# A change to a kernel

A Trainium2 kernel in Tile. Each change is traced through the code before it is run; then its result is given, and at the end why.

## The inputs

The reference program's inputs, by name, type and shape:

~~~text
x: float32 [32, 64, 512]
cond_2048: float32 [32, 512]
L0_cond_W_ih: float32 [512, 1536]
L0_cond_W_hh: float32 [512, 1536]
L0_cond_b_ih: float32 [1536]
L0_cond_b_hh: float32 [1536]
L0_attn_gamma: float32 [512]
L0_attn_Wq: float32 [512, 2048]
L0_attn_Wkv: float32 [512, 256]
L0_attn_Wo: float32 [2048, 512]
L0_cond2_coupling: float32 [512, 512]
L0_cond2_bias: float32 [512]
L0_ffn_w_gate: float32 [1408, 512]
L0_ffn_w_up: float32 [1408, 512]
L0_ffn_w_down: float32 [512, 1408]
L0_ffn_up_reorder_index: int32 [512]
L0_ffn_down_reorder_index: int32 [1408]
~~~

## The kernel

This version passes the check below. Parts that the changes do not touch are left out, as marked.

~~~python
from contextlib import ExitStack
import concourse.bass as bass
import concourse.tile as tile
from concourse import mybir
from concourse._compat import with_exitstack
F16 = mybir.dt.float16
F32 = mybir.dt.float32
I32 = mybir.dt.int32
AF = mybir.ActivationFunctionType
ALU = mybir.AluOpType
AX = mybir.AxisListType
PSUM = bass.MemoryType.PSUM
DRAM = bass.MemoryType.DRAM
P = 128
NB = 32
TB = 8
NT = NB * TB
D = 512
KC = D // P
H = 16
FF = 1408
FC = FF // P
WS = 256.0
IWS = 1.0 / WS
DT, EPS_F, ALPHA, BETA, CLAMP = 0.01, 0.08, 0.7, 0.8, 20.0
EXPO = 0x7F800000
FLOOR8 = 2.0**-6
ROUND8 = 1.5 * 2.0**20
@with_exitstack
def fused(ctx: ExitStack, tc: tile.TileContext, x, cond, wih, whh, bih, bhh, gamma,
          wq, wkv, wo, coup, fbias, wg, wu, wdt, uidx, didx, cos, sin, mask, ident, out, T=64):
    nc = tc.nc
    V, S, G, PE, SY = nc.vector, nc.scalar, nc.gpsimd, nc.tensor, nc.sync
    NBLK = T // TB
    a_half = 0.5 * DT
    kS = a_half * IWS
    per = ctx.enter_context(tc.tile_pool(name="per", bufs=1))
    dram = ctx.enter_context(tc.tile_pool(name="dram", bufs=1, space=DRAM))
    psr = ctx.enter_context(tc.tile_pool(name="psr", bufs=1, space=PSUM))
    psb = ctx.enter_context(tc.tile_pool(name="psb", bufs=3, space=PSUM))
    def bank(name, shape=(P, 512), dt=F32):
        return psb.tile(list(shape), dt, tag="bank", name=name)
    id32 = per.tile([P, P], F32, name="id32")
    id16 = per.tile([P, P], F16, name="id16")
    avg = per.tile([P, P], F32, name="avg")
    ones = per.tile([P, P], F32, name="ones")
    nhalf = per.tile([P, 2], F32, name="nhalf")
    cos_s = per.tile([P, T], F32, name="cos_s")
    sin_s = per.tile([P, T], F32, name="sin_s")
    mask_s = per.tile([P, 64], F32, name="mask_s")
    gam = per.tile([P, KC], F32, name="gam")
    gam_s = per.tile([P, KC], F32, name="gam_s")
    def constants():
        SY.dma_start(id32, ident)
        S.copy(id16, id32)
        V.memset(avg, 1.0 / D)
        V.memset(ones, 1.0)
        G.memset(nhalf, -0.5)
        SY.dma_start(cos_s, cos)
        SY.dma_start(sin_s, sin)
        SY.dma_start(mask_s, mask)
        SY.dma_start(gam, gamma)
        V.tensor_scalar(gam_s, gam, WS, None, ALU.mult)
    xn_d = [dram.tile([P, 2, KC, NT], F16, name=f"xn_d{n}") for n in range(NBLK)]
    x1_d = [dram.tile([P, KC, NT], F32, name=f"x1_d{n}") for n in range(NBLK)]
    wq_d = [dram.tile([P, KC, 2, P], F16, name=f"wq_d{h}") for h in range(H)]
    wgu_d = dram.tile([P, KC, 2, FF], F16, name="wgu_d")
    wdn_d = dram.tile([P, FC, D], F16, name="wdn_d")
    wsc = per.tile([P, 3, FC], F32, name="wsc")
    wsd = per.tile([P, KC], F32, name="wsd")
    umask = per.tile([P, KC], F32, name="umask")
    wkv_s = per.tile([P, KC, 2, 2 * P], F16, name="wkv_s")
    cpl = per.tile([P, KC, 2, D], F16, name="cpl")
    def split_w(pool, dst, src, width, scale, bufs=3):
        for c0 in range(0, width, 1024):
            w = min(1024, width - c0)
            st = pool.tile([P, 1024], F32, tag="wst", name="wst", bufs=bufs)
            SY.dma_start(st[:, :w], src[:, c0:c0 + w])
            hi, lo = dst[:, 0, c0:c0 + w], dst[:, 1, c0:c0 + w]
            S.activation(hi, st[:, :w], AF.Copy, scale=scale)
            V.scalar_tensor_tensor(lo, st[:, :w], scale, hi, ALU.mult, ALU.subtract)
    def quant(y, tmp, dst, e1, e2):
        V.tensor_scalar(tmp.bitcast(I32), y.bitcast(I32), EXPO, None, ALU.bitwise_and)
        V.tensor_scalar(tmp, tmp, FLOOR8, ROUND8, ALU.max, ALU.mult)
        e1.tensor_tensor(y, y, tmp, ALU.add)
        e2.tensor_tensor(dst, y, tmp, ALU.subtract)
    stA1, stA2 = ExitStack(), ExitStack()
    pa = stA2.enter_context(tc.tile_pool(name="pa", bufs=1, side="right"))
    px = stA1.enter_context(tc.tile_pool(name="px", bufs=1))
    wih_s = px.tile([P, KC, 2, 3 * D], F16, name="wih_s")
    whh_s = pa.tile([P, KC, 2, 3 * D], F16, name="whh_s")
    brow = pa.tile([1, 4, D], F32, name="brow")
    SY.dma_start(brow[:, 0:3, :], bih.rearrange("(o g d) -> o g d", o=1, g=3))
    brow2 = pa.tile([1, 3, D], F32, name="brow2")
    SY.dma_start(brow2, bhh.rearrange("(o g d) -> o g d", o=1, g=3))
    V.tensor_tensor(brow[:, 0:2, :], brow[:, 0:2, :], brow2[:, 0:2, :], ALU.add)
    V.tensor_copy(brow[:, 3, :], brow2[:, 2, :])
    bhl = pa.tile([2, 4, D], F16, name="bhl")
    blo = pa.tile([1, 4, D], F16, name="blo")
    V.tensor_scalar(bhl[0:1], brow, WS, None, ALU.mult)
    V.scalar_tensor_tensor(blo, brow, WS, bhl[0:1], ALU.mult, ALU.subtract)
    SY.dma_start(bhl[1:2], blo)
    one2 = pa.tile([2, P], F16, name="one2")
    V.memset(one2, 1.0)
    h0 = pa.tile([P, KC, NB], F32, name="h0")
    SY.dma_start(h0, cond.rearrange("(k p) b -> p k b", p=P))
    def load_x(n):
        xt = px.tile([P, KC, NT], F32, tag="xt", name="xt", bufs=1)
        SY.dma_start(xt, x[:, n * TB:(n + 1) * TB, :].rearrange("(k p) t b -> p k (t b)", p=P))
        xs = px.tile([P, KC, 2, NT], F16, tag="xs", name="xs", bufs=1)
        for k in range(KC):
            S.copy(xs[:, k, 0, :], xt[:, k, :])
            G.tensor_tensor(xs[:, k, 1, :], xt[:, k, :], xs[:, k, 0, :], ALU.subtract)
        return xs
    ST = 2 * NB
    def gates_in(q, xs):
        t0 = (q % 4) * ST
        pr = psr.tile([P, KC, 2, 2, NB], F32, tag=f"r{q % 2}", name="pr")
        pz = psr.tile([P, KC, 2, 2, NB], F32, tag=f"r{2 + q % 2}", name="pz")
        pn = bank("ps_gi", (P, KC, ST))
        for g, out in ((0, lambda m: pr[:, m, :, 0, :]), (2, lambda m: pn[:, m, :]), (1, lambda m: pz[:, m, :, 0, :])):
            for m in range(KC):
                c = (g * KC + m) * P
                PE.matmul(out(m), bhl[:, g, m * P:(m + 1) * P], one2[:, :ST],
                          start=(m == 0), stop=False, skip_group_check=True)
                for k in range(KC):
                    for i, (wl, xl) in enumerate(((0, 0), (1, 0), (0, 1))):
                        PE.matmul(out(m), wih_s[:, k, wl, c:c + P], xs[:, k, xl, t0:t0 + ST],
                                  start=False, stop=(m == KC - 1 and k == KC - 1 and i == 2), skip_group_check=True)
        gn = pa.tile([P, KC, ST], F32, tag="gn", name="gn", bufs=2)
        S.copy(gn, pn)
        return pr, pz, gn
    def rec_mm(out, w, mbase, hh, part, start=False):
        for m in range(KC):
            c = (mbase + m) * P
            for k in range(KC):
                if part == 0:
                    PE.matmul(out(m)[:, 1, :], w[:, k, 1, c:c + P], hh[:, k, 0, :],
                              start=(start and m == 0 and k == 0), stop=False, skip_group_check=True)
                else:
                    PE.matmul(out(m), w[:, k, 0, c:c + P], hh[:, k, :, :],
                              start=False, stop=(m == KC - 1 and k == KC - 1), skip_group_check=True)
    def gru_step(gates, hprev, hh, hs, i):
        def t4(tag, bufs=1):
            return pa.tile([P, KC, NB], F32, tag=tag, name=tag, bufs=bufs)
        pr, pz, gn = gates
        j = i % 2
        pn = psr.tile([P, KC, 2, NB], F32, tag="r4", name="pn")
        def rr(m):
            return pr[:, m, j, :, :]
        def zz(m):
            return pz[:, m, j, :, :]
        def nn_(m):
            return pn[:, m, :, :]
        for m in range(KC):
            PE.matmul(pn[:, m, 0, :], bhl[:, 3, m * P:(m + 1) * P], one2[:, :NB],
                      start=(m == 0), stop=False, skip_group_check=True)
        rec_mm(rr, whh_s, 0, hh, 0)
        rec_mm(rr, whh_s, 0, hh, 1)
        rec_mm(nn_, whh_s, 8, hh, 0)
        rec_mm(nn_, whh_s, 8, hh, 1)
        rec_mm(zz, whh_s, 4, hh, 0)
        rec_mm(zz, whh_s, 4, hh, 1)
        tr = t4("g_tr")
        r = t4("g_r")
        V.tensor_reduce(r, pr[:, :, j, :, :].rearrange("p m h b -> p m b h"), AX.X, ALU.add)
        S.activation(tr, r, AF.Tanh, scale=0.5 * IWS)
        hn = t4("g_hn")
        V.tensor_reduce(hn, pn.rearrange("p m h b -> p m b h"), AX.X, ALU.add)
        V.scalar_tensor_tensor(hn, tr, 1.0, hn, ALU.add, ALU.mult)
        V.scalar_tensor_tensor(hn, hn, 0.5, gn[:, :, j * NB:(j + 1) * NB], ALU.mult, ALU.add)
        nn = t4("g_n")
        S.activation(nn, hn, AF.Tanh, scale=IWS)
        z = t4("g_z")
        V.tensor_reduce(z, pz[:, :, j, :, :].rearrange("p m h b -> p m b h"), AX.X, ALU.add)
        tz = t4("g_tz")
        S.activation(tz, z, AF.Tanh, scale=0.5 * IWS)
        d5 = t4("g_d")
        V.tensor_tensor(d5, hprev, nn, ALU.subtract)
        e = t4("g_e")
        V.scalar_tensor_tensor(e, tz, 1.0, d5, ALU.add, ALU.mult)
        hh2 = pa.tile([P, KC, 2, NB], F16, tag="hh", name="hh", bufs=2)
        V.scalar_tensor_tensor(hh2[:, :, 0, :], e, 0.5, nn, ALU.mult, ALU.add)
        hnew = hs[:, :, i, :]
        V.scalar_tensor_tensor(hnew, e, 0.5, nn, ALU.mult, ALU.add)
        V.tensor_tensor(hh2[:, :, 1, :], hnew, hh2[:, :, 0, :], ALU.subtract)
        return hnew, hh2
    def norm(n, hs):
        h2 = hs.rearrange("p k t b -> p k (t b)")
        def t1(tag):
            return pa.tile([P, NT], F32, tag=tag, name=tag, bufs=1)
        s = t1("l_s")
        G.tensor_tensor(s, h2[:, 0, :], h2[:, 1, :], ALU.add)
        G.tensor_tensor(s, s, h2[:, 2, :], ALU.add)
        G.tensor_tensor(s, s, h2[:, 3, :], ALU.add)
        pm = bank("ps_m", (P, 2, NT))
        PE.matmul(pm[:, 0, :], avg, s, start=True, stop=True)
        xc = pa.tile([P, KC, NT], F32, tag="l_xc", name="l_xc", bufs=1)
        for k in range(KC):
            V.tensor_tensor(xc[:, k, :], h2[:, k, :], pm[:, 0, :], ALU.subtract)
        s = t1("l_s")
        S.activation(s, xc[:, 0, :], AF.Square)
        for k in range(1, KC):
            sq = t1("l_sq")
            S.activation(sq, xc[:, k, :], AF.Square)
            G.tensor_tensor(s, s, sq, ALU.add)
        pv = bank("ps_v", (P, 2))
        for j in range(2):
            PE.matmul(pv[:, j:j + 1], s[:, j * P:(j + 1) * P], avg[:, 0:1], start=True, stop=True)
        va = pa.tile([P, 2], F32, tag="l_v", name="l_v", bufs=1)
        V.tensor_scalar(va, pv, 1e-5, None, ALU.add)
        G.tensor_tensor(va, va, nhalf, ALU.pow)
        dg = pa.tile([P, 2, P], F32, tag="l_sq", name="l_dg", bufs=1)
        for j in range(2):
            V.tensor_scalar(dg[:, j, :], id32, va[:, j:j + 1], None, ALU.mult)
        pb_ = bank("ps_rs", (P, NT))
        PE.matmul(pb_, ones, dg.rearrange("p j m -> p (j m)"), start=True, stop=True)
        xn = pa.tile([P, 2, KC, NT], F16, tag="xn", name="xn", bufs=1)
        for k in range(KC):
            V.tensor_tensor(xc[:, k, :], xc[:, k, :], pb_, ALU.mult)
            src = xc[:, k, :].rearrange("p (t b) -> p b t", b=NB)
            hi = xn[:, 0, k, :].rearrange("p (b t) -> p b t", b=NB)
            lo = xn[:, 1, k, :].rearrange("p (b t) -> p b t", b=NB)
            S.copy(hi, src)
            G.tensor_tensor(lo, src, hi, ALU.subtract)
        SY.dma_start(xn_d[n], xn)
    def ffn_prep(pp):
        d32 = didx.bitcast(I32)
        dix = pp.tile([P, FC, 2], I32, name="dix")
        G.dma_start(dix, d32.rearrange("(c p w) -> p c w", p=P, w=2))
        ddx = pp.tile([P, FC, 2], I32, name="ddx")
# ... lines 232 to 234 left out
        uix = pp.tile([P, KC, 2], I32, name="uix")
        G.dma_start(uix, uidx.bitcast(I32).rearrange("(c p w) -> p c w", p=P, w=2))
        uf = pp.tile([P, KC], F32, name="uf")
        V.tensor_copy(uf, uix[:, :, 0])
        io = pp.tile([P, D], F32, tag="tm", name="io", bufs=2)
        G.iota(io, [[1, D]], base=0, channel_multiplier=0, allow_small_or_imprecise_dtypes=True)
        oh = pp.tile([P, KC, D], F16, tag="wst", name="oh", bufs=3)
        for c in range(KC):
            V.tensor_scalar(oh[:, c, :], io, uf[:, c:c + 1], None, ALU.is_equal)
        one16 = pp.tile([P, P], F16, name="one16")
# ... lines 245 to 248 left out
        cnt = pp.tile([P, D], F32, name="cnt")
        V.tensor_copy(cnt, pc)
        msk = pp.tile([P, D], F32, name="msk")
# ... lines 252 to 259 left out
        for c in range(FC):
            for s, w in enumerate((wg, wu)):
                wt = pp.tile([P, D], F32, tag="wt", name="wt", bufs=2)
                G.indirect_dma_start(wt, None, w, bass.IndirectOffsetOnAxis(ap=ddx[:, c, 0:1], axis=0))
                tm = pp.tile([P, D], F32, tag="tm", name="tm", bufs=2)
                G.tensor_tensor(tm, wt, msk, ALU.mult)
                am = pp.tile([P, 1], F32, tag="am", name="am", bufs=4)
                V.tensor_reduce(am, tm, AX.X, ALU.max, apply_absolute_value=True)
                V.tensor_scalar(wsc[:, s, c:c + 1], am, 1.0 / (448.0 * 448.0), None, ALU.mult)
                rc = pp.tile([P, 1], F32, tag="rc", name="rc", bufs=4)
# ... lines 270 to 273 left out
                q16 = pp.tile([P, D], F16, tag="q16", name="q16", bufs=1)
# ... lines 275 to 278 left out
                wr = pp.tile([P, KC, P], F16, tag="wr", name="wr", bufs=1)
# ... lines 280 to 282 left out
        def wd_tile(c):
            wd = pp.tile([P, D], F32, tag="wt", name="wd", bufs=2)
            G.indirect_dma_start(wd, None, wdt, bass.IndirectOffsetOnAxis(ap=dix[:, c, 0:1], axis=0))
            return wd
        mx = pp.tile([P, D], F32, tag="tm", name="mx", bufs=2)
        mn = pp.tile([P, D], F32, tag="tm", name="mn", bufs=2)
# ... lines 289 to 298 left out
        am = pp.tile([P, KC], F32, name="amd")
        V.tensor_reduce(am, pt, AX.X, ALU.max)
        V.tensor_scalar(wsd, am, 1.0 / (448.0 * 448.0), None, ALU.mult)
        rc = pp.tile([P, KC], F32, name="rcd")
        V.reciprocal(rc, am)
        V.tensor_scalar(rc, rc, 448.0, None, ALU.mult)
        dg = pp.tile([P, KC, P], F32, tag="wt", name="dgd", bufs=2)
        for k in range(KC):
            V.tensor_scalar(dg[:, k, :], id32, rc[:, k:k + 1], None, ALU.mult)
        pb_ = bank("ps_rc")
        PE.matmul(pb_, ones, dg.rearrange("p k m -> p (k m)"), start=True, stop=True)
        rcb = pp.tile([P, D], F32, name="rcb")
        S.copy(rcb, pb_)
        yield
        for c in range(FC):
            y = wd_tile(c)
            G.tensor_tensor(y, y, rcb, ALU.mult)
            tm = pp.tile([P, D], F32, tag="tm", name="tm", bufs=2)
            q16 = pp.tile([P, D], F16, tag="q16", name="q16", bufs=1)
            quant(y, tm, q16, G, G)
            SY.dma_start(wdn_d[:, c, :], q16)
            yield
        V.tensor_tensor(wsc[:, 1, :], wsc[:, 1, :], wsc[:, 0, :], ALU.mult)
        V.tensor_scalar(wsc[:, 2, :], wsc[:, 0, :], 0.5, None, ALU.mult)
        V.tensor_scalar(wsc[:, 1, :], wsc[:, 1, :], 0.5, None, ALU.mult)
    xs = load_x(0)
    for k in range(KC):
        split_w(pa, wih_s[:, k], wih[k * P:(k + 1) * P, :], 3 * D, WS)
    for k in range(KC):
        split_w(pa, whh_s[:, k], whh[k * P:(k + 1) * P, :], 3 * D, WS)
    constants()
    hprev = h0
    hh = pa.tile([P, KC, 2, NB], F16, tag="hh", name="hh", bufs=2)
    V.tensor_copy(hh[:, :, 0, :], h0)
    V.tensor_tensor(hh[:, :, 1, :], h0, hh[:, :, 0, :], ALU.subtract)
    gates = [gates_in(0, xs), gates_in(1, xs)]
    for k in range(KC):
        split_w(pa, wkv_s[:, k], wkv[k * P:(k + 1) * P, :], 2 * P, gam_s[:, k:k + 1])
        split_w(pa, cpl[:, k], coup[k * P:(k + 1) * P, :], D, WS)
    def wq_prep():
        for k in range(KC):
            for g in range(H // 4):
                st = pa.tile([P, 4, P], F32, tag="wst", name="wst", bufs=3)
                SY.dma_start(st, wq[k * P:(k + 1) * P, g * 512:(g + 1) * 512].rearrange("p (h c) -> p h c", h=4))
                sp = pa.tile([P, 4, 2, P], F16, tag="wsp", name="wsp", bufs=2)
                S.activation(sp[:, :, 0, :], st, AF.Copy, scale=gam_s[:, k:k + 1])
                V.scalar_tensor_tensor(sp[:, :, 1, :], st, gam_s[:, k:k + 1], sp[:, :, 0, :], ALU.mult, ALU.subtract)
                for h in range(4):
                    SY.dma_start(wq_d[4 * g + h][:, k], sp[:, h])
            yield
    import itertools
    bulk = itertools.chain(wq_prep(), ffn_prep(pa))
    px2 = None
    for n in range(NBLK):
        hs = pa.tile([P, KC, TB, NB], F32, tag="hs", name="hs", bufs=2)
        for i in range(TB):
            with tc.high_priority():
                hprev, hh = gru_step(gates[i // 2 % 2], hprev, hh, hs, i)
            if i % 2 == 1:
                q = 4 * n + i // 2 + 2
                if q % 4 == 0 and q // 4 < NBLK:
                    xs = load_x(q // 4)
                if q // 4 < NBLK:
                    gates[q % 2] = gates_in(q, xs)
        norm(n, hs)
        for _ in range(4 if n < NBLK - 1 else 100):
            next(bulk, None)
        if n == NBLK - 2:
            stA1.close()
            pw = ctx.enter_context(tc.tile_pool(name="pw", bufs=1, reuse_waits="tile"))
            wo_s = pw.tile([P, H, 2, D], F16, name="wo_s")
            for h in range(H):
                split_w(pa, wo_s[:, h], wo[h * P:(h + 1) * P, :], D, WS)
    stA2.close()
    pb = ctx.enter_context(tc.tile_pool(name="pb", bufs=1, side="right", reuse_waits="tile"))
    kk = pb.tile([P, 2, NB, T], F16, name="kk")
    G.memset(kk, 0.0)
    vv = pb.tile([P, NB, 2, P], F16, name="vv")
    G.memset(vv, 0.0)
    at2 = [pb.tile([P, 8, 2, 64], F16, name=f"at{j}") for j in range(2)]
    for a in at2:
        G.memset(a, 0.0)
    bsc = pb.tile([P, KC], F32, name="bsc")
    SY.dma_start(bsc, fbias)
    V.tensor_scalar(bsc, bsc, -ALPHA / BETA, a_half, ALU.add, ALU.mult)
    wgu = pb.tile([P, KC, 2, FF], F16, name="wgu")
    wdn = pb.tile([P, FC, D], F16, name="wdn")
    def bc_t(tab, n):
        return tab[:, n * TB:(n + 1) * TB].unsqueeze(1).broadcast_to([P, NB, TB])
    def mm3(ps, wT, xn):
        for k in range(KC):
            for q, (wl, xl) in enumerate(((0, 0), (0, 1), (1, 0))):
                PE.matmul(ps, wT(k, wl), xn[:, xl, k, :],
                          start=(k == 0 and q == 0), stop=(k == KC - 1 and q == 2))
    def rotate(n, ps, hi, lo):
        sw = pb.tile([P, NB, TB], F32, tag="sw", name="sw", bufs=2)
        p3 = ps.rearrange("p (b t) -> p b t", b=NB)
        S.copy(sw[0:64], p3[64:128])
        S.copy(sw[64:128], p3[0:64])
        t1 = pb.tile([P, NB, TB], F32, tag="t1", name="t1", bufs=2)
        V.tensor_tensor(t1, p3, bc_t(cos_s, n), ALU.mult)
        G.tensor_tensor(sw, sw, bc_t(sin_s, n), ALU.mult)
        G.tensor_tensor(t1, t1, sw, ALU.add)
        S.copy(hi, t1)
        V.tensor_tensor(lo, t1, hi, ALU.subtract)
    def attn_block(n):
        j0, jn = n * TB, (n + 1) * TB
        xn = pb.tile([P, 2, KC, NT], F16, tag="xnb", name="xnb", bufs=2)
        SY.dma_start(xn, xn_d[n])
        x1 = pb.tile([P, KC, TB, NB], F32, tag="x1", name="x1", bufs=2)
        SY.dma_start(x1, x[:, j0:jn, :].rearrange("(k p) t b -> p k t b", p=P))
        pk = bank("ps_k", (P, NT))
        mm3(pk, lambda k, l: wkv_s[:, k, l, 0:P], xn)
        rotate(n, pk, kk[:, 0, :, j0:jn], kk[:, 1, :, j0:jn])
        for g in range(2):
            pv = bank("ps_v2", (P, P))
            for k in range(KC):
                for q, (xl, wl) in enumerate(((0, 0), (0, 1), (1, 0))):
                    PE.matmul(pv, xn[:, xl, k, g * P:(g + 1) * P], wkv_s[:, k, wl, P:2 * P],
                              start=(k == 0 and q == 0), stop=(k == KC - 1 and q == 2))
            vt = pb.tile([P, 2, P], F16, tag="vt", name="vt", bufs=2)
            S.activation(vt[:, 0, :], pv, AF.Copy, scale=IWS)
            V.scalar_tensor_tensor(vt[:, 1, :], pv, IWS, vt[:, 0, :], ALU.mult, ALU.subtract)
            for b in range(16):
                for dup in (0, 64):
                    SY.dma_start(vv[dup + j0:dup + jn, g * 16 + b, :, :], vt[b * TB:(b + 1) * TB, :, :])
        qo = pb.tile([P, NB, 2, P], F16, tag="qo", name="qo", bufs=1)
        for h2 in range(H // 2):
            ps = bank("ps_q", (P, 2, NT))
            for j in range(2):
                h = 2 * h2 + j
                wqh = pb.tile([P, KC, 2, P], F16, tag="wqh", name="wqh", bufs=4)
                SY.dma_start(wqh, wq_d[h])
                mm3(ps[:, j, :], lambda k, l: wqh[:, k, l, :], xn)
                rotate(n, ps[:, j, :], qo[:, :, 0, h * TB:(h + 1) * TB], qo[:, :, 1, h * TB:(h + 1) * TB])
        for g in range(4):
            at = at2[g % 2]
            ps = bank("ps_s", (P, 8, 64))
            for j in range(8):
                b = g * 8 + j
                for q, (ql, kl) in enumerate(((0, 0), (0, 1), (1, 0))):
                    PE.matmul(ps[:, j, 0:jn], qo[:, b, ql, :], kk[:, kl, b, 0:jn], start=(q == 0), stop=(q == 2))
            s = pb.tile([P, 8, 64], F32, tag="sm", name="sm", bufs=2)
            sv = s[:, :, 0:jn]
            V.tensor_tensor(sv, ps[:, :, 0:jn], mask_s[:, 64 - jn:64].unsqueeze(1).broadcast_to([P, 8, jn]), ALU.add)
            mx = pb.tile([P, 8], F32, tag="mx", name="mx", bufs=2)
            V.tensor_reduce(mx, sv, AX.X, ALU.max)
            G.tensor_tensor(sv, sv, mx.unsqueeze(2).broadcast_to([P, 8, jn]), ALU.subtract)
            S.activation(sv, sv, AF.Exp, scale=P ** -0.5)
            sm = pb.tile([P, 8], F32, tag="ss", name="ss", bufs=2)
            V.tensor_reduce(sm, sv, AX.X, ALU.add)
            V.reciprocal(sm, sm)
            G.tensor_tensor(sv, sv, sm.unsqueeze(2).broadcast_to([P, 8, jn]), ALU.mult)
            S.copy(at[:, :, 0, 0:jn], sv)
            V.tensor_tensor(at[:, :, 1, 0:jn], sv, at[:, :, 0, 0:jn], ALU.subtract)
            pt = bank("ps_t", (P, 8, P), F16)
            for j in range(8):
                PE.transpose(pt[:, j, :], at[:, j, :, :].rearrange("p l c -> p (l c)"), id16)
            aT = pb.tile([P, 8, P], F16, tag="aT", name="aT", bufs=2)
            S.copy(aT, pt)
            for j4 in range(2):
                po = bank("ps_o", (P, 4, P))
                for j in range(4):
                    b = g * 8 + j4 * 4 + j
                    for l in range(2):
                        PE.matmul(po[:, j, :], vv[:, b, l, :], aT[:, j4 * 4 + j, :], start=(l == 0), stop=(l == 1))
                b0 = g * 8 + j4 * 4
                S.copy(qo[:, b0:b0 + 4, 0, :], po)
                V.tensor_tensor(qo[:, b0:b0 + 4, 1, :], po, qo[:, b0:b0 + 4, 0, :], ALU.subtract)
        for m in range(KC):
            ps = bank("ps_x1", (P, NT))
            for h in range(H):
                for q, (wl, ol) in enumerate(((0, 0), (0, 1), (1, 0))):
                    PE.matmul(ps, wo_s[:, h, wl, m * P:(m + 1) * P], qo[:, :, ol, h * TB:(h + 1) * TB],
                              start=(h == 0 and q == 0), stop=(h == H - 1 and q == 2))
            V.scalar_tensor_tensor(x1[:, m], ps.rearrange("p (b t) -> p t b", b=NB), IWS, x1[:, m], ALU.mult, ALU.add)
            SY.dma_start(x1_d[n][:, m], x1[:, m].rearrange("p t b -> p (t b)"))
            S.activation(x1[:, m], x1[:, m], AF.Identity, bias=bsc[:, m:m + 1], scale=a_half)
        return x1
    q1 = pb.tile([P, KC, NB], F32, name="q0")
    SY.dma_start(q1, cond.rearrange("(k p) b -> p k b", p=P))
    pi = pb.tile([P, KC, NB], F32, tag="f_pi", name="pi0", bufs=2)
    V.tensor_scalar(pi, q1, -ALPHA / BETA, a_half, ALU.add, ALU.mult)
    PLO, PHI = a_half * (-CLAMP - ALPHA / BETA), a_half * (CLAMP - ALPHA / BETA)
    A_, c_ = a_half * a_half * EPS_F, a_half * EPS_F * BETA
# ... lines 484 to 489 left out
    def fhn_step(q1, pi, drv, dst):
        def t4(tag, bufs=1):
            return pb.tile([P, KC, NB], F32, tag=tag, name=tag, bufs=bufs)
        def stt(out, a, k, b, op1=ALU.add):
            V.scalar_tensor_tensor(out, a, k, b, ALU.mult, op1)
        def couple(q):
            tt = pb.tile([P, KC, 2, NB], F16, tag="f_tt", name="f_tt", bufs=2)
            S.activation(tt[:, :, 0, :], q, AF.Tanh)
            th = t4("f_th")
            S.activation(th, q, AF.Tanh)
            V.tensor_tensor(tt[:, :, 1, :], th, tt[:, :, 0, :], ALU.subtract)
            nev[0] += 1
            ps = psr.tile([P, KC, 2, NB], F32, tag=f"r{nev[0] % 2}", name="pf")
            rec_mm(lambda m: ps[:, m, :, :], cpl, 0, tt, 0, start=True)
            rec_mm(lambda m: ps[:, m, :, :], cpl, 0, tt, 1)
            return ps
        def local(q, f):
            s, v = t4("f_s"), t4("f_v")
            S.activation(s, q, AF.Square, scale=(f / 3.0) ** 0.5)
            V.scalar_tensor_tensor(v, s, -f, q, ALU.add, ALU.mult)
            return v
        def finish(ps, base, k, tag):
            q = t4(tag)
            stt(q, ps[:, :, 1, :], k, base)
            stt(q, ps[:, :, 0, :], k, q)
            return q
        om, r1, r2, tt_, y, f, g, b = (t4(x) for x in ("f_om", "f_r1", "f_r2", "f_t", "f_y", "f_f", "f_g", "f_b"))
        ps = couple(q1)
# ... lines 518 to 529 left out
        ps = couple(q2)
# ... lines 531 to 539 left out
        ps = couple(q3)
# ... lines 541 to 549 left out
        ps = couple(q4)
# ... lines 551 to 558 left out
        pn = t4("f_pi", 2)
# ... lines 560 to 562 left out
    FT = 4 * NB
    def row_max(src, tag):
        m1 = pb.tile([P, FT], F32, tag="m1", name="m1", bufs=1)
        V.tensor_reduce(m1, src.rearrange("p c t -> p t c"), AX.X, ALU.max, apply_absolute_value=True)
        pt = fbank("ps_mt", (P, P))
        PE.transpose(pt, m1, id32)
        am = pb.tile([P, 2], F32, tag="am", name="am", bufs=2)
        V.tensor_reduce(am[:, 0:1], pt, AX.X, ALU.max)
        V.reciprocal(am[:, 1:2], am[:, 0:1])
        dg = pb.tile([P, 2, P], F32, tag="dg", name="dg", bufs=1)
        V.tensor_scalar(dg[:, 0, :], id32, am[:, 0:1], None, ALU.mult)
        V.tensor_scalar(dg[:, 1, :], id32, am[:, 1:2], 448.0, ALU.mult, ALU.mult)
        pb_ = fbank("ps_bc", (P, 2, FT))
        PE.matmul(pb_.rearrange("p j m -> p (j m)"), ones, dg.rearrange("p j m -> p (j m)"), start=True, stop=True)
        ab = pb.tile([P, 2, FT], F32, tag=f"ab{tag}", name="ab", bufs=1)
        S.copy(ab, pb_)
        return ab[:, 0, :], ab[:, 1, :]
    nf = [0]
    def fbank(name, shape, dt=F32):
        nf[0] += 1
        return psr.tile(list(shape), dt, tag=f"r{2 + nf[0] % 2}", name=name)
    def ffn_tile(i, qt):
        n, o = i // 2, (i % 2) * FT
        x1 = pb.tile([P, KC, FT], F32, tag="x1c", name="x1c", bufs=1)
        SY.dma_start(x1, x1_d[n][:, :, o:o + FT])
        qm = pb.tile([P, KC, FT], F32, tag="tmq", name="qm", bufs=1)
        for k in range(KC):
            V.tensor_scalar(qm[:, k, :], qt[:, k, :], umask[:, k:k + 1], None, ALU.mult)
        ab, rc = row_max(qm, "x")
        qx = pb.tile([P, KC, FT], F16, tag="qx", name="qx", bufs=1)
        y = pb.tile([P, KC, FT], F32, tag="qy", name="qy", bufs=1)
        G.tensor_tensor(y, qt, rc.unsqueeze(1).broadcast_to([P, KC, FT]), ALU.mult)
        tm = pb.tile([P, KC, FT], F32, tag="tmq", name="tmq", bufs=1)
        quant(y, tm, qx, V, G)
        tt = pb.tile([P, FC, FT], F32, tag="tt", name="tt", bufs=1)
        for c0 in range(0, FC, 2):
            nc_ = min(2, FC - c0)
            ps = fbank("ps_gu", (P, 2, 2, FT))
            for c in range(c0, c0 + nc_):
                for s in range(2):
                    for k in range(KC):
                        PE.matmul(ps[:, c - c0, s, :], wgu[:, k, s, c * P:(c + 1) * P], qx[:, k, :],
                                  start=(k == 0), stop=(k == KC - 1))
            g = pb.tile([P, 2, FT], F32, tag="g", name="g", bufs=2)
            V.tensor_tensor(g[:, 0:nc_], ps[:, 0:nc_, 0, :], ab.unsqueeze(1).broadcast_to([P, nc_, FT]), ALU.mult)
            th = pb.tile([P, 2, FT], F32, tag="th", name="th", bufs=1)
            for c in range(c0, c0 + nc_):
                S.activation(th[:, c - c0], g[:, c - c0], AF.Tanh, scale=wsc[:, 2, c:c + 1])
            V.scalar_tensor_tensor(g[:, 0:nc_], th[:, 0:nc_], 1.0, g[:, 0:nc_], ALU.add, ALU.mult)
            for c in range(c0, c0 + nc_):
                V.scalar_tensor_tensor(tt[:, c], ps[:, c - c0, 1, :], wsc[:, 1, c:c + 1], g[:, c - c0], ALU.mult, ALU.mult)
        at_, rc = row_max(tt, "t")
        G.tensor_tensor(at_, at_, ab, ALU.mult)
        tq = pb.tile([P, FC, FT], F16, tag="tq", name="tq", bufs=1)
        for c0 in range(0, FC, 4):
            c1 = min(FC, c0 + 4)
            y = tt[:, c0:c1, :]
            V.tensor_tensor(y, y, rc.unsqueeze(1).broadcast_to([P, c1 - c0, FT]), ALU.mult)
            tm = pb.tile([P, KC, FT], F32, tag="tmq", name="tmq", bufs=1)
            quant(y, tm[:, 0:c1 - c0, :], tq[:, c0:c1, :], V, G)
        ps = fbank("ps_dn", (P, KC, FT))
        for m in range(KC):
            for c in range(FC):
                PE.matmul(ps[:, m, :], wdn[:, c, m * P:(m + 1) * P], tq[:, c, :], start=(c == 0), stop=(c == FC - 1))
            y = pb.tile([P, FT], F32, tag="yo", name="yo", bufs=2)
            V.scalar_tensor_tensor(y, ps[:, m, :], wsd[:, m:m + 1], at_, ALU.mult, ALU.mult)
            G.tensor_tensor(x1[:, m, :], y, x1[:, m, :], ALU.add)
        SY.dma_start(out[:, i * FT:(i + 1) * FT].rearrange("(k p) t -> p k t", p=P), x1)
    dr = attn_block(0)
    SY.dma_start(wgu, wgu_d)
    SY.dma_start(wdn, wdn_d)
    done = []
    for n in range(NBLK):
        cur, trc = dr, []
        for i in range(TB):
            if i % 4 == 0:
                trc.append(pb.tile([P, KC, 4, NB], F32, tag="trc", name="trc", bufs=4))
            with tc.high_priority():
                q1, pi = fhn_step(q1, pi, cur[:, :, i, :], trc[-1][:, :, i % 4, :])
        if n + 1 < NBLK:
            dr = attn_block(n + 1)
        for j, tr in enumerate(done):
            ffn_tile(2 * (n - 1) + j, tr.rearrange("p k t b -> p k (t b)"))
        done = trc
    for j, tr in enumerate(done):
        ffn_tile(2 * (NBLK - 1) + j, tr.rearrange("p k t b -> p k (t b)"))
_NAMES = ["x", "cond_2048", "L0_cond_W_ih", "L0_cond_W_hh", "L0_cond_b_ih", "L0_cond_b_hh", "L0_attn_gamma",
          "L0_attn_Wq", "L0_attn_Wkv", "L0_attn_Wo", "L0_cond2_coupling", "L0_cond2_bias", "L0_ffn_w_gate",
          "L0_ffn_w_up", "L0_ffn_w_down", "L0_ffn_up_reorder_index", "L0_ffn_down_reorder_index"]
def layouts(inputs, T=64):
    import numpy as np
    a = {k: np.asarray(inputs[k]) for k in _NAMES}
    a["x"] = np.ascontiguousarray(a["x"][:, :T].transpose(2, 1, 0))
    a["cond_2048"] = np.ascontiguousarray(a["cond_2048"].T)
    for k, c in (("L0_attn_gamma", KC), ("L0_cond2_bias", KC)):
        a[k] = np.ascontiguousarray(a[k].reshape(c, P).T)
    a["L0_cond2_coupling"] = np.ascontiguousarray(a["L0_cond2_coupling"].T)
    a["L0_ffn_w_down"] = np.ascontiguousarray(a["L0_ffn_w_down"].T)
    for k in ("L0_ffn_up_reorder_index", "L0_ffn_down_reorder_index"):
        a[k] = a[k].astype(np.int64)
    a = {k: np.ascontiguousarray(v) for k, v in a.items()}
    f = np.float32
    freq = f(1.0) / f(10000.0) ** (np.arange(0, P, 2, dtype=f) / f(P))
    ang = (np.arange(T, dtype=f)[None, :] * freq[:, None]).astype(f)
    a["cos"] = (np.concatenate([np.cos(ang), np.cos(ang)]) * f(IWS)).astype(f)
    a["sin"] = (np.concatenate([-np.sin(ang), np.sin(ang)]) * f(IWS)).astype(f)
    col, row = np.arange(64)[None, :] - 56, np.arange(P)[:, None] % TB
    a["mask"] = np.where(col > row, f(-3e38), f(0)).astype(f)
    a["ident"] = np.eye(P, dtype=f)
    return a
def program(arrays, T=64):
    import concourse.bacc as bacc
    nc = bacc.Bacc("TRN2", target_bir_lowering=False, num_devices=1)
    named, args = {}, []
    for name, v in arrays.items():
        named[f"in_{name}_dram"] = v
        args.append(nc.dram_tensor(f"in_{name}_dram", v.shape, mybir.dt.from_np(v.dtype), kind="ExternalInput").ap())
    args.append(nc.dram_tensor("out_0_dram", (D, T * NB), F32, kind="ExternalOutput").ap())
    with tile.TileContext(nc, schedule_with_timeline_sim=True) as tc:
        fused(tc, *args, T=T)
    return nc, named
def kernel(**inputs):
    import numpy as np
    from concourse.bass_utils import run_bass_kernel_spmd
    nc, named = program(layouts(inputs))
    r = run_bass_kernel_spmd(nc, [named], core_ids=[0])
    got = r.results[0]["out_0_dram"]
    return np.ascontiguousarray(got.reshape(D, 64, NB).transpose(2, 1, 0))
~~~

## The check

Each version is built for the chip and then run in the instruction-level simulator with its race detector on. The run must end, and the outputs must be finite and agree with the reference within bounds. A version can fail by a data race, a semaphore race, a deadlock, NaN or inf, wrong values, a read of memory that it has not written, or a refusal by the build. The simulator fills memory that was never written with NaN and refuses most reads of bytes that still belong to an earlier tile. Tile gives a tile its slot at its first write; tiles of one tag take their slots in the order in which the code first writes them, while other ready work may be reordered; a deadlock over slots is found when the kernel is built.

## Change 1, to the kernel above

~~~diff
--- before.py
+++ after.py
@@ -1,4 +1,5 @@
-from contextlib import ExitStack
+import heapq
+from contextlib import ExitStack, contextmanager
 import concourse.bass as bass
 import concourse.tile as tile
 from concourse import mybir
@@ -26,20 +27,216 @@
 EXPO = 0x7F800000
 FLOOR8 = 2.0**-6
 ROUND8 = 1.5 * 2.0**20
+class Plan:
+    LAG = {"PE": 200.0, "V": 145.0, "S": 170.0, "G": 160.0, "SY": 0.0}
+    OWN = {"PE": 0.0, "V": 130.0, "S": 145.0, "G": 105.0, "SY": 0.0}
+    SLACK = 150.0
+    GROUP = 260.0
+    LATE = 100.0
+    def __init__(self, tc):
+        self.tc, self.ops, self.wr, self.rd, self.psum = tc, [], {}, {}, {}
+        self.users, self.prev, self.rings, self.masks = {}, {}, {}, {}
+        self.prio, self.group = (9, 0.0), None
+    @contextmanager
+    def at(self, *prio):
+        old, self.prio = self.prio, prio
+        yield
+        self.prio = old
+    def region(self, ap):
+        dims, size = ap.ap, ap.nbytes() // ap.size()
+        key = (ap.tensor.name, ap.offset, dims, size)
+        if key not in self.masks:
+            row = dims[0][0]
+            p0, off = divmod(ap.offset, row)
+            spans = [(off, 1)]
+            for step, num in dims[:0:-1]:
+                if step == 0 or num == 1:
+                    continue
+                w = spans[0][1]
+                if step <= w:
+                    spans = [(o, w + step * (num - 1)) for o, _ in spans]
+                else:
+                    spans = [(o + i * step, w) for o, _ in spans for i in range(num)]
+            mask = 0
+            for o, w in spans:
+                a, b = o * size // 16, ((o + w) * size + 15) // 16
+                mask |= ((1 << (b - a)) - 1) << a
+            self.masks[key] = (p0, p0 + dims[0][1], mask)
+        return self.masks[key]
+    def touch(self, i, ap, wr, pre):
+        name = ap.tensor.name
+        self.users.setdefault(name, []).append(i)
+        if wr and name in self.prev:
+            pre.update(self.users.get(self.prev[name], ()))
+        if ap.space == PSUM:
+            if name in self.psum:
+                pre.add(self.psum[name])
+            self.psum[name] = i
+            return
+        writers, readers = self.wr.setdefault(name, {}), self.rd.setdefault(name, {})
+        if ap.space == DRAM:
+            if wr:
+                writers.setdefault(None, []).append(i)
+            else:
+                pre.update(writers.get(None, ()))
+            return
+        r = self.region(ap)
+        p0, p1, m = r
+        for log in ((writers, readers) if wr else (writers,)):
+            for q in list(log):
+                if q[2] & m and q[0] < p1 and p0 < q[1]:
+                    pre.update(log[q])
+                    if wr and p0 <= q[0] and q[1] <= p1 and not q[2] & ~m:
+                        del log[q]
+        if wr:
+            writers[r] = [i]
+        else:
+            readers.setdefault(r, []).append(i)
+    def add(self, eng, cost, call, out, ins, late=0.0):
+        g = self.group
+        if eng == "PE" and g and self.ops and self.ops[-1] is g and g["eng"] == "PE" and g["out"] == out.tensor.name \
+                and g["prio"] == self.prio and g["cost"] + cost <= self.GROUP:
+            i, op = len(self.ops) - 1, g
+            op["cost"] += cost
+            op["calls"].append(call)
+        else:
+            i = len(self.ops)
+            op = {"eng": eng, "cost": cost, "calls": [call], "prio": self.prio, "pre": set(), "late": late,
+                  "out": out.tensor.name}
+            self.ops.append(op)
+            self.group = op
+        for ap in ins:
+            self.touch(i, ap, False, op["pre"])
+        self.touch(i, out, True, op["pre"])
+        op["pre"].discard(i)
+    def order(self):
+        ops = self.ops
+        post = [[] for _ in ops]
+        wait = [len(o["pre"]) for o in ops]
+        ready = [0.0] * len(ops)
+        for i, o in enumerate(ops):
+            for j in o["pre"]:
+                post[j].append(i)
+        soon = {e: [] for e in self.LAG}
+        now = {e: [] for e in self.LAG}
+        free = dict.fromkeys(self.LAG, 0.0)
+        for i, o in enumerate(ops):
+            if not wait[i]:
+                heapq.heappush(soon[o["eng"]], (0.0, o["prio"], i))
+        done = []
+        for _ in ops:
+            while True:
+                t, e = min((max(free[e], 0.0 if now[e] else soon[e][0][0]), e) for e in free if now[e] or soon[e])
+                while soon[e] and soon[e][0][0] <= t:
+                    _, p, i = heapq.heappop(soon[e])
+                    heapq.heappush(now[e], (p, i))
+                p, i = now[e][0]
+                if p[0] == 0:
+                    heapq.heappop(now[e])
+                    break
+                due = min((r for r, q, _ in soon[e] if q[0] == 0), default=None)
+                if due is None or t + ops[i]["cost"] <= due + self.LATE:
+                    heapq.heappop(now[e])
+                    break
+                fit = [c for c in now[e] if t + ops[c[1]]["cost"] <= due + self.LATE]
+                if fit:
+                    c = min(fit)
+                    now[e].remove(c)
+                    heapq.heapify(now[e])
+                    i = c[1]
+                    break
+                free[e] = due
+            o = ops[i]
+            free[e] = end = t + o["cost"]
+            o["t"] = t
+            done.append(i)
+            for j in post[i]:
+                q = ops[j]
+                lag = self.OWN[e] if q["eng"] == e else self.LAG[e] + (self.SLACK if q["prio"][0] > 1 else 0.0)
+                ready[j] = max(ready[j], end + o["late"] + lag)
+                wait[j] -= 1
+                if not wait[j]:
+                    heapq.heappush(soon[q["eng"]], (ready[j], q["prio"], j))
+        return done
+    def run(self):
+        with self.tc.manual_schedule():
+            for i in self.order():
+                for fn, a, kw in self.ops[i]["calls"]:
+                    fn(*a, **kw)
+        self.ops, self.group = [], None
+        for d in (self.wr, self.rd, self.psum, self.users, self.prev, self.masks):
+            d.clear()
+class Pool:
+    def __init__(self, plan, tc, ctx, **kw):
+        self.plan, self.bufs = plan, kw["bufs"]
+        self.pool = ctx.enter_context(tc.tile_pool(**kw))
+    def tile(self, shape, dt, name, tag=None, bufs=None):
+        kw = {} if tag is None else {"tag": tag, "bufs": bufs or self.bufs}
+        t = self.pool.tile(shape, dt, name=name, **kw)
+        if tag is not None:
+            ring = self.plan.rings.setdefault((id(self), tag), [])
+            n = bufs or self.bufs
+            if len(ring) >= n:
+                self.plan.prev[t.tensor.name] = ring[-n]
+            ring.append(t.tensor.name)
+        return t
+class Engine:
+    def __init__(self, plan, key, real):
+        self.plan, self.key, self.real = plan, key, real
+    def __getattr__(self, name):
+        fn, key, plan = getattr(self.real, name), self.key, self.plan
+        def call(out, *args, **kw):
+            ins = [getattr(a, "ap", a) if isinstance(a, bass.IndirectOffsetOnAxis) else a
+                   for a in (*args, *kw.values())]
+            ins = [a for a in ins if isinstance(a, bass.AP)]
+            n = out.size() // out.shape[0]
+            late = 0.0
+            if key == "PE":
+                cost = max(25.0, 0.4375 * n)
+                if ins[0].dtype == F32:
+                    cost = max(213.0, 4 * cost)
+                    cost = 4 * 0.4375 * max(n, 128)
+            elif key == "V":
+                n = max(n, ins[0].size() // ins[0].shape[0]) if ins else n
+                sb = out.space != PSUM and all(a.space != PSUM for a in ins)
+                cost = 68.0 + n * (6.5 if name == "reciprocal" else
+                                   0.52 if sb and name in ("tensor_scalar", "tensor_copy", "memset") else 1.04)
+                if any(a.size() == a.shape[0] for a in ins[1:]):
+                    cost += 61.0
+            elif key == "S":
+                cost = (51.0 if ins[0].space == PSUM else 94.0) + 0.833 * n + (93.0 if len(ins) > 1 else 0.0)
+            elif key == "G":
+                if "dma" in name:
+                    cost, late = 1040.0, 3000.0
+                else:
+                    cost = 148.0 + n * (2.1 if name == "tensor_tensor" else 0.94)
+            else:
+                cost, late = 560.0, 1600.0 + out.nbytes() / 150.0
+            plan.add(key, cost, (fn, (out, *args), kw), out, ins, late)
+        return call
 @with_exitstack
 def fused(ctx: ExitStack, tc: tile.TileContext, x, cond, wih, whh, bih, bhh, gamma,
           wq, wkv, wo, coup, fbias, wg, wu, wdt, uidx, didx, cos, sin, mask, ident, out, T=64):
     nc = tc.nc
-    V, S, G, PE, SY = nc.vector, nc.scalar, nc.gpsimd, nc.tensor, nc.sync
+    plan = Plan(tc)
+    V, S, G, PE, SY = (Engine(plan, k, e) for k, e in (
+        ("V", nc.vector), ("S", nc.scalar), ("G", nc.gpsimd), ("PE", nc.tensor), ("SY", nc.sync)))
+    def pool(ctx, **kw):
+        return Pool(plan, tc, ctx, **kw)
     NBLK = T // TB
     a_half = 0.5 * DT
     kS = a_half * IWS
-    per = ctx.enter_context(tc.tile_pool(name="per", bufs=1))
-    dram = ctx.enter_context(tc.tile_pool(name="dram", bufs=1, space=DRAM))
-    psr = ctx.enter_context(tc.tile_pool(name="psr", bufs=1, space=PSUM))
-    psb = ctx.enter_context(tc.tile_pool(name="psb", bufs=3, space=PSUM))
+    per = pool(ctx, name="per", bufs=1)
+    dram = pool(ctx, name="dram", bufs=1, space=DRAM)
+    psr = pool(ctx, name="psr", bufs=1, space=PSUM)
+    psb = pool(ctx, name="psb", bufs=2, space=PSUM)
+    nb, nbanks = [0], [2]
     def bank(name, shape=(P, 512), dt=F32):
-        return psb.tile(list(shape), dt, tag="bank", name=name)
+        nb[0] += 1
+        j = nb[0] % nbanks[0]
+        if j < 2:
+            return psb.tile(list(shape), dt, tag="bank", name=name)
+        return psr.tile(list(shape), dt, tag=f"r{j + 2}", name=name)
     id32 = per.tile([P, P], F32, name="id32")
     id16 = per.tile([P, P], F16, name="id16")
     avg = per.tile([P, P], F32, name="avg")
@@ -85,8 +282,8 @@
         e1.tensor_tensor(y, y, tmp, ALU.add)
         e2.tensor_tensor(dst, y, tmp, ALU.subtract)
     stA1, stA2 = ExitStack(), ExitStack()
-    pa = stA2.enter_context(tc.tile_pool(name="pa", bufs=1, side="right"))
-    px = stA1.enter_context(tc.tile_pool(name="px", bufs=1))
+    pa = pool(stA2, name="pa", bufs=1, side="right")
+    px = pool(stA1, name="px", bufs=1)
     wih_s = px.tile([P, KC, 2, 3 * D], F16, name="wih_s")
     whh_s = pa.tile([P, KC, 2, 3 * D], F16, name="whh_s")
     brow = pa.tile([1, 4, D], F32, name="brow")
@@ -117,7 +314,7 @@
         t0 = (q % 4) * ST
         pr = psr.tile([P, KC, 2, 2, NB], F32, tag=f"r{q % 2}", name="pr")
         pz = psr.tile([P, KC, 2, 2, NB], F32, tag=f"r{2 + q % 2}", name="pz")
-        pn = bank("ps_gi", (P, KC, ST))
+        pn = psr.tile([P, KC, ST], F32, tag="r5", name="ps_gi")
         for g, out in ((0, lambda m: pr[:, m, :, 0, :]), (2, lambda m: pn[:, m, :]), (1, lambda m: pz[:, m, :, 0, :])):
             for m in range(KC):
                 c = (g * KC + m) * P
@@ -321,20 +518,22 @@
         V.tensor_tensor(wsc[:, 1, :], wsc[:, 1, :], wsc[:, 0, :], ALU.mult)
         V.tensor_scalar(wsc[:, 2, :], wsc[:, 0, :], 0.5, None, ALU.mult)
         V.tensor_scalar(wsc[:, 1, :], wsc[:, 1, :], 0.5, None, ALU.mult)
-    xs = load_x(0)
-    for k in range(KC):
-        split_w(pa, wih_s[:, k], wih[k * P:(k + 1) * P, :], 3 * D, WS)
-    for k in range(KC):
-        split_w(pa, whh_s[:, k], whh[k * P:(k + 1) * P, :], 3 * D, WS)
-    constants()
-    hprev = h0
-    hh = pa.tile([P, KC, 2, NB], F16, tag="hh", name="hh", bufs=2)
-    V.tensor_copy(hh[:, :, 0, :], h0)
-    V.tensor_tensor(hh[:, :, 1, :], h0, hh[:, :, 0, :], ALU.subtract)
-    gates = [gates_in(0, xs), gates_in(1, xs)]
-    for k in range(KC):
-        split_w(pa, wkv_s[:, k], wkv[k * P:(k + 1) * P, :], 2 * P, gam_s[:, k:k + 1])
-        split_w(pa, cpl[:, k], coup[k * P:(k + 1) * P, :], D, WS)
+    with plan.at(2,):
+        xs = load_x(0)
+        for k in range(KC):
+            split_w(pa, wih_s[:, k], wih[k * P:(k + 1) * P, :], 3 * D, WS)
+        gates = [gates_in(0, xs), gates_in(1, xs)]
+        for k in range(KC):
+            split_w(pa, whh_s[:, k], whh[k * P:(k + 1) * P, :], 3 * D, WS)
+        constants()
+        hprev = h0
+        hh = pa.tile([P, KC, 2, NB], F16, tag="hh", name="hh", bufs=2)
+        V.tensor_copy(hh[:, :, 0, :], h0)
+        V.tensor_tensor(hh[:, :, 1, :], h0, hh[:, :, 0, :], ALU.subtract)
+    with plan.at(4,):
+        for k in range(KC):
+            split_w(pa, wkv_s[:, k], wkv[k * P:(k + 1) * P, :], 2 * P, gam_s[:, k:k + 1])
+            split_w(pa, cpl[:, k], coup[k * P:(k + 1) * P, :], D, WS)
     def wq_prep():
         for k in range(KC):
             for g in range(H // 4):
@@ -348,29 +547,35 @@
             yield
     import itertools
     bulk = itertools.chain(wq_prep(), ffn_prep(pa))
-    px2 = None
     for n in range(NBLK):
         hs = pa.tile([P, KC, TB, NB], F32, tag="hs", name="hs", bufs=2)
         for i in range(TB):
-            with tc.high_priority():
+            with plan.at(0,):
                 hprev, hh = gru_step(gates[i // 2 % 2], hprev, hh, hs, i)
             if i % 2 == 1:
                 q = 4 * n + i // 2 + 2
-                if q % 4 == 0 and q // 4 < NBLK:
-                    xs = load_x(q // 4)
-                if q // 4 < NBLK:
-                    gates[q % 2] = gates_in(q, xs)
-        norm(n, hs)
-        for _ in range(4 if n < NBLK - 1 else 100):
-            next(bulk, None)
+                with plan.at(2,):
+                    if q % 4 == 0 and q // 4 < NBLK:
+                        xs = load_x(q // 4)
+                    if q // 4 < NBLK:
+                        gates[q % 2] = gates_in(q, xs)
+        with plan.at(3,):
+            norm(n, hs)
+        with plan.at(4,):
+            for _ in range(4 if n < NBLK - 1 else 100):
+                next(bulk, None)
         if n == NBLK - 2:
+            plan.run()
             stA1.close()
-            pw = ctx.enter_context(tc.tile_pool(name="pw", bufs=1, reuse_waits="tile"))
+            pw = pool(ctx, name="pw", bufs=1, reuse_waits="tile")
             wo_s = pw.tile([P, H, 2, D], F16, name="wo_s")
-            for h in range(H):
-                split_w(pa, wo_s[:, h], wo[h * P:(h + 1) * P, :], D, WS)
+            with plan.at(4,):
+                for h in range(H):
+                    split_w(pa, wo_s[:, h], wo[h * P:(h + 1) * P, :], D, WS)
+    plan.run()
     stA2.close()
-    pb = ctx.enter_context(tc.tile_pool(name="pb", bufs=1, side="right", reuse_waits="tile"))
+    nbanks[0] = 4
+    pb = pool(ctx, name="pb", bufs=1, side="right", reuse_waits="tile")
     kk = pb.tile([P, 2, NB, T], F16, name="kk")
     G.memset(kk, 0.0)
     vv = pb.tile([P, NB, 2, P], F16, name="vv")
@@ -403,6 +608,7 @@
         V.tensor_tensor(lo, t1, hi, ALU.subtract)
     def attn_block(n):
         j0, jn = n * TB, (n + 1) * TB
+        plan.prio = (3, n - 1.0)
         xn = pb.tile([P, 2, KC, NT], F16, tag="xnb", name="xnb", bufs=2)
         SY.dma_start(xn, xn_d[n])
         x1 = pb.tile([P, KC, TB, NB], F32, tag="x1", name="x1", bufs=2)
@@ -424,14 +630,17 @@
                     SY.dma_start(vv[dup + j0:dup + jn, g * 16 + b, :, :], vt[b * TB:(b + 1) * TB, :, :])
         qo = pb.tile([P, NB, 2, P], F16, tag="qo", name="qo", bufs=1)
         for h2 in range(H // 2):
+            plan.prio = (3, n - 1 + 0.05 + 0.05 * h2)
             ps = bank("ps_q", (P, 2, NT))
             for j in range(2):
+                wqh = pb.tile([P, KC, 2, P], F16, tag="wqh", name="wqh", bufs=4)
+                SY.dma_start(wqh, wq_d[2 * h2 + j])
+                mm3(ps[:, j, :], lambda k, l: wqh[:, k, l, :], xn)
+            for j in range(2):
                 h = 2 * h2 + j
-                wqh = pb.tile([P, KC, 2, P], F16, tag="wqh", name="wqh", bufs=4)
-                SY.dma_start(wqh, wq_d[h])
-                mm3(ps[:, j, :], lambda k, l: wqh[:, k, l, :], xn)
                 rotate(n, ps[:, j, :], qo[:, :, 0, h * TB:(h + 1) * TB], qo[:, :, 1, h * TB:(h + 1) * TB])
         for g in range(4):
+            plan.prio = (3, n - 1 + 0.45 + 0.05 * g)
             at = at2[g % 2]
             ps = bank("ps_s", (P, 8, 64))
             for j in range(8):
@@ -466,6 +675,7 @@
                 S.copy(qo[:, b0:b0 + 4, 0, :], po)
                 V.tensor_tensor(qo[:, b0:b0 + 4, 1, :], po, qo[:, b0:b0 + 4, 0, :], ALU.subtract)
         for m in range(KC):
+            plan.prio = (3, n - 1 + 0.65 + 0.08 * m)
             ps = bank("ps_x1", (P, NT))
             for h in range(H):
                 for q, (wl, ol) in enumerate(((0, 0), (0, 1), (1, 0))):
@@ -583,6 +793,8 @@
         return psr.tile(list(shape), dt, tag=f"r{2 + nf[0] % 2}", name=name)
     def ffn_tile(i, qt):
         n, o = i // 2, (i % 2) * FT
+        key = n + 1 + 0.5 * (i % 2)
+        plan.prio = (3, key)
         x1 = pb.tile([P, KC, FT], F32, tag="x1c", name="x1c", bufs=1)
         SY.dma_start(x1, x1_d[n][:, :, o:o + FT])
         qm = pb.tile([P, KC, FT], F32, tag="tmq", name="qm", bufs=1)
@@ -596,6 +808,7 @@
         quant(y, tm, qx, V, G)
         tt = pb.tile([P, FC, FT], F32, tag="tt", name="tt", bufs=1)
         for c0 in range(0, FC, 2):
+            plan.prio = (3, key + 0.1 + 0.02 * c0)
             nc_ = min(2, FC - c0)
             ps = fbank("ps_gu", (P, 2, 2, FT))
             for c in range(c0, c0 + nc_):
@@ -611,6 +824,7 @@
             V.scalar_tensor_tensor(g[:, 0:nc_], th[:, 0:nc_], 1.0, g[:, 0:nc_], ALU.add, ALU.mult)
             for c in range(c0, c0 + nc_):
                 V.scalar_tensor_tensor(tt[:, c], ps[:, c - c0, 1, :], wsc[:, 1, c:c + 1], g[:, c - c0], ALU.mult, ALU.mult)
+        plan.prio = (3, key + 0.35)
         at_, rc = row_max(tt, "t")
         G.tensor_tensor(at_, at_, ab, ALU.mult)
         tq = pb.tile([P, FC, FT], F16, tag="tq", name="tq", bufs=1)
@@ -620,6 +834,7 @@
             V.tensor_tensor(y, y, rc.unsqueeze(1).broadcast_to([P, c1 - c0, FT]), ALU.mult)
             tm = pb.tile([P, KC, FT], F32, tag="tmq", name="tmq", bufs=1)
             quant(y, tm[:, 0:c1 - c0, :], tq[:, c0:c1, :], V, G)
+        plan.prio = (3, key + 0.45)
         ps = fbank("ps_dn", (P, KC, FT))
         for m in range(KC):
             for c in range(FC):
@@ -637,7 +852,7 @@
         for i in range(TB):
             if i % 4 == 0:
                 trc.append(pb.tile([P, KC, 4, NB], F32, tag="trc", name="trc", bufs=4))
-            with tc.high_priority():
+            with plan.at(0,):
                 q1, pi = fhn_step(q1, pi, cur[:, :, i, :], trc[-1][:, :, i % 4, :])
         if n + 1 < NBLK:
             dr = attn_block(n + 1)
@@ -646,6 +861,7 @@
         done = trc
     for j, tr in enumerate(done):
         ffn_tile(2 * (NBLK - 1) + j, tr.rearrange("p k t b -> p k (t b)"))
+    plan.run()
 _NAMES = ["x", "cond_2048", "L0_cond_W_ih", "L0_cond_W_hh", "L0_cond_b_ih", "L0_cond_b_hh", "L0_attn_gamma",
           "L0_attn_Wq", "L0_attn_Wkv", "L0_attn_Wo", "L0_cond2_coupling", "L0_cond2_bias", "L0_ffn_w_gate",
           "L0_ffn_w_up", "L0_ffn_w_down", "L0_ffn_up_reorder_index", "L0_ffn_down_reorder_index"]
~~~

### Trace

1. The hunks in order.
- Imports: `heapq`, `contextmanager`.
- `Plan`: records ops, finds predecessors from SBUF regions, PSUM tile names, DRAM names and ring predecessors, then list-schedules and replays under `tc.manual_schedule()`.
- `Pool`: wraps `tile`, keeps a ring per (pool, tag). `Engine`: records calls instead of issuing.
- `fused` head: `psb` bufs 3→2; `bank` alternates over `nbanks`.
- `pa`, `px` through `Pool`; `ps_gi` moves to new tag `r5`.
- Setup: gates before `whh`; priorities instead of program order.
- GRU loop: `plan.at`, `plan.run()` before `stA1.close()` and before `stA2.close()`; `pw` wrapped.
- `nbanks[0] = 4`, `pb` wrapped.
- `attn_block`: priorities; both `mm3` of a pair precede both `rotate`.
- `ffn_tile`: priorities. End: a last `plan.run()`.

2. PSUM count. Tags `r0`..`r5` with bufs=1 are 6 banks, `psb` 2, total 8 of 8. `pr` is 4·2·2·32 = 512 fp32, one bank; `ps_t` is 8·128·2 B = 2 KiB. Phase two: `couple` uses r0/r1, `fbank` r2/r3, `bank` r4/r5 and the two of `psb`. The space fits exactly.

3. PSUM order. Can the planner separate an accumulation chain? `pre.add(self.psum[name])` then `self.psum[name] = i` chains every access of one tile in code order, so `start=(m == 0)` stays the first matmul in its bank and `rec_mm` follows `gates_in`. In the reordered `ps_q`, the j=1 `start` comes after j=0's chain has ended; per the Trainium skill it clears bits, not data, so the later reads of j=0 are intact. The `lambda` over `wqh` is called before rebinding.

4. SBUF regions. Test `src = xc[:, k, :].rearrange("p (t b) -> p b t")`: reversed dims give step 32 ×8, spans of width 1, then step 1 ×32 widens each to 32: the full 256 elements. Step 0 is skipped. `bhl[1:2]` has offset 2048, row 2048, so p0 = 1. Masks round out to 16 bytes, so error is toward extra edges. In-place ops add themselves and `discard(i)` removes that. A covering write deletes older entries only after taking them as predecessors.

5. Does `order()` end? Every predecessor has a smaller index, since grouping only extends the last op, so the graph has no cycle. In the hold-back branch, `due` is greater than t because everything at or before t was moved into `now`; `free[e] = due` therefore advances. It terminates.

6. Wrapper arguments. `V.memset` has no inputs, guarded by `if ins else n`; `G.iota` does not index `ins`; `indirect_dma_start` has its offset `ap` unpacked. Outputs are first positionals in the printed calls. `ffn_prep` and `fhn_step` are partly left out; nothing is concluded from them.

7. Setup move. `gates_in(0..1)` reads `bhl`, `one2`, `wih_s`, `xs`; all are recorded earlier. `gam_s` and `id32` come from `constants()` and are read afterwards. Nothing is read before its writer is recorded.

8. Rings. A tile's write takes `self.users.get(self.prev[name])`. For `pr` at q=2: tag r0, previous q=0, whose steps 0 and 1 are recorded before `gates_in(2)`. For `xs` (bufs=1) the previous users are four `gates_in`, all recorded before `load_x`. Within one tag and one batch the order holds.

9. Reuse between pools. The planner knows only names and rings of one pool and tag. Where do two pools share bytes? `px` holds `wih_s` (4·2·1536·2 = 24576 B), `xt` (4·256·4 = 4096 B) and `xs` (4·2·256·2 = 4096 B): 32768 B per partition. `pw` holds `wo_s`: 16·2·512·2 = 32768 B, opened on the same side just after `stA1.close()`. The sizes are equal, so `wo_s` is meant to take the bytes of `px`, with `reuse_waits="tile"`.

10. Is `px` finished at the close? T=64 gives NBLK=8, and the close is at the end of n=6. First trip n=0: i=1 gives q=2, i=7 gives q=5. At n=6: i=1 q=26, i=3 q=27, i=5 q=28 with `load_x(7)`, i=7 q=29. At n=7: i=1 gives q = 28+0+2 = 30 and 30//4 = 7 < 8, so `gates_in(30, xs)` runs; i=3 gives q=31 likewise. Both read `wih_s` and `xs` after the close. So `wo_s` may be written only after the matmuls of q=31.

11. How did the earlier version bear this? It recorded the `wo` split before n=7 too, but Tile scheduled: ready work may be reordered, so the `wo_s` writes could stand aside until the `px` tiles were released, while GRU work went on. That freedom is removed by `with self.tc.manual_schedule():`, which replays the planner's order.

12. Does the planner hold `wo_s` back? The batch after `plan.run()` begins with `split_w(pa, wo_s[:, h], ...)` at prio (4,). For `hi`, `touch` finds no writers or readers under `wo_s`'s name; it is an untagged tile, so `prev` has no entry. Its only predecessor is the DMA into `wst`. There is no edge from `gates_in(30)` or `gates_in(31)`.

13. Times. First `wst` DMA: cost 560, late 1600 + 262144/150 ≈ 3348, lag 0 + SLACK 150: ready near 4.1 µs. `gates_in(31)` writes `pr` with tag r1, whose previous tile (q=29) is read by steps i=2 and 3 of n=7. One step has 100 PE matmuls at about 25–28 ns, over 2.5 µs, plus a serial chain of V and S ops with lags of 130–200 ns. Four steps come to well above 10 µs. Priority 0 delays S ops only by short holds; S is mostly idle, and the `hi` op costs about 0.5 to 0.6 µs, which fits in a gap such as the one during the PE phase. So the first `S.activation(hi, ...)` into `wo_s` is placed before the last reads of `wih_s`.

14. Consequence. The first write of `wo_s` needs slot bytes held by `wih_s`/`xs`, released only after all their accessors, including q=30 and q=31. Those matmuls need r0/r1 freed by GRU steps whose Tanh runs on ScalarE. ScalarE is strict FIFO, and the wanted Tanh ops stand behind the blocked `hi` write. The fixed order then has a cycle: write of `wo_s` → release of `wih_s` → `gates_in(31)` → step 3 Tanh on ScalarE → write of `wo_s`. Such a slot deadlock is found at the build.

15. Could it show otherwise? If the closed pool counted as released at once, the matmuls would read bytes already given to `wo_s`, which is a stale-tile read. But late accessors held the release in the passing version, and releases depend on all accessors, so the wait is the more likely form.

16. The second close: `plan.run()` precedes `stA2.close()`, and no later line reads `pa` tiles; `wkv_s`, `cpl`, `wsc` are in `per`. That closes.

17. Forecast: the region, PSUM and ring logic hold, but the planner lacks the edge from `px`'s last readers at q=30, 31 to `wo_s`. With a fixed order this should be a deadlock over slots at build; a read of another tile's bytes comes second.

Verdict before the run: it deadlocks (chance of passing: 10 in 100).

### Result

The version deadlocked.

~~~text
DeadlockException: Deadlock detected!
Tile wst_13437 (needed by I-13785, InstDMACopy from kernel.py::165) is waiting for a slot of tag 'wst' (without tag= or offset=, a tile's tag is its name) of pool 'pa' (bufs=3); all of that tag's slots are held by wst_13434, wst_13435, wst_13436.
Tile pn_13475 (needed by I-13835, InstMatmult from kernel.py::165) is waiting for a slot of tag 'r4' of pool 'psr' (bufs=1); all of that tag's slots are held by pn_13461.
If the tiles on a line above must be live at the same time, raise bufs= for their tag or give some of them another tag.
  line 903, in kernel: nc, named = program(layouts(inputs))
  line 897, in program: with tile.TileContext(nc, schedule_with_timeline_sim=True) as tc:
~~~

## Trying a fix

Steps 12 to 14 found it. wst_13434 to wst_13436 are the first three `wo` stagings, held for writes into `wo_s`; pn_13475 is step 2's `pn` in the last block, behind step 1's pn_13461. The split must be recorded after `gates_in(31)`.

~~~diff
--- before.py
+++ after.py
@@ -560,4 +560,12 @@
                     if q // 4 < NBLK:
                         gates[q % 2] = gates_in(q, xs)
+                if q == 4 * NBLK - 1:
+                    plan.run()
+                    stA1.close()
+                    pw = pool(ctx, name="pw", bufs=1, reuse_waits="tile")
+                    wo_s = pw.tile([P, H, 2, D], F16, name="wo_s")
+                    with plan.at(4,):
+                        for h in range(H):
+                            split_w(pa, wo_s[:, h], wo[h * P:(h + 1) * P, :], D, WS)
         with plan.at(3,):
             norm(n, hs)
@@ -565,12 +573,4 @@
             for _ in range(4 if n < NBLK - 1 else 100):
                 next(bulk, None)
-        if n == NBLK - 2:
-            plan.run()
-            stA1.close()
-            pw = pool(ctx, name="pw", bufs=1, reuse_waits="tile")
-            wo_s = pw.tile([P, H, 2, D], F16, name="wo_s")
-            with plan.at(4,):
-                for h in range(H):
-                    split_w(pa, wo_s[:, h], wo[h * P:(h + 1) * P, :], D, WS)
     plan.run()
     stA2.close()
~~~

q reaches 31 at n=7, i=3. Every reader of `wih_s` and `xs` is then replayed before `px` closes and before any write of `wo_s`, so the cycle has no edge back. Space is unchanged: 32768 bytes follow 32768. The batch now ends inside a block; rings persist and later operations come later in replay anyway. The main risk is a second fault in the third batch, which this deadlock may have hidden. Chance of passing: 77 in 100.

The patched version passed the check.

The pass confirms that moving the block after `gates_in(31, xs)` removes the deadlock; the patched version was not run on a chip. The patch cures the fault for the check. `Plan` itself still draws no edge from one pool to another; the moved `plan.run()` supplies the order. "must be recorded after `gates_in(31)`" is too strong: separate bytes for `wo_s` would need no such order. The message names neither `wo_s` nor `px`; that link comes from the code and is borne out by the patch.

## Why change 1 failed

The deciding rule, from the code: under a fixed order no last user of a closed pool may wait, through data, slots or an engine's queue, for work placed behind the first write that reuses its bytes. An edge from those users to that write, or a `plan.run()` after they are recorded, ensures this. `Plan` sees only tensor names and the rings of one pool and tag. Before the change, Tile could let other ready work pass a blocked `wo_s` write.

On a chip. The build stops while the instructions are being ordered, so no program exists and nothing reaches a chip.

The trace in hindsight. Steps 9 to 12 decided it: equal 32768-byte sizes, two reads after the close, no edge to `wo_s`. The sums in steps 9, 10 and 13 recount correctly.

Step 14 is inexact in "`gates_in(31)` → step 3 Tanh on ScalarE": tags r1 and r3 are freed by step 3's V reduces of `pr` and `pz`, which take no data from that step's Tanh. Their data tie to ScalarE is step 2's Tanh, through the `hh` that step 3's matmuls read. By the tile numbers PE likely stopped already at step 2's `pn`, before `gates_in(31)`.

Step 13's "short holds" and step 15's choice were guesses; the result settles step 15 as a wait, not a stale read. In the patched version a wait of `wo_s` for `px` can end, as all `px` reads are issued before the close. Step 6 set aside the left-out lines of `ffn_prep` and `fhn_step`.

To carry over. When a change replaces the scheduler's freedom with a replayed order, list the last users of each closed pool and check that the planner orders them before the first write of the tile that takes over its bytes, since name and tag tracking does not see that reuse.
